# A change to a kernel

A Trainium2 kernel in raw Bass. Each change is traced through the code before it is run; then its result is given, and at the end why.

## The inputs

From the reference program:

~~~python
kernel_name = 'mk_adaln_d1_jaxref_r8_32c2e7'
~~~

The reference program's inputs, by name, type and shape:

~~~text
L0_attn_hidden_states: float32 [2, 1024, 256]
L0_attn_c_attn_w: float32 [256, 768]
L0_attn_c_attn_b: float32 [768]
L0_attn_c_proj_w: float32 [256, 256]
L0_attn_c_proj_b: float32 [256]
L0_attn_cam_gate: float32 [128]
L0_attn_cam_w0: float32 [1]
L0_attn_cam_w1: float32 [1]
L0_ffn_proj1: float32 [1024, 256]
L0_ffn_proj1_bias: float32 [1024]
L0_ffn_proj2: float32 [256, 1024]
L0_ffn_proj2_bias: float32 [256]
L0_ffn_gate_w: float32 [256, 8]
L0_c: float32 [2, 256]
L0_wmod: float32 [256, 1536]
~~~

## The kernel

This version passes the check below. Parts that the changes do not touch are left out, as marked.

~~~python
import concourse.bass as bass
from concourse import mybir
from contextlib import ExitStack
F32 = mybir.dt.float32
F32R = mybir.dt.float32r
ACT = mybir.ActivationFunctionType
ALU = mybir.AluOpType
AX = mybir.AxisListType
P = 128
B, S, E, H = 2, 1024, 256, 1024
DK = 128
EC, HC = E // P, H // P
T = S // P
HALF = 512
TH = HALF // P
QSCALE = 0.25
# ... lines 17 to 23 stand in the diff
    x_v = x.rearrange("b (t p) e -> p (b t) e", p=P)
    out_v = out.rearrange("b (t p) e -> p (b t) e", p=P)
    ctx = ExitStack()
    raw, raw_ffn = ExitStack(), ExitStack()
    with ctx:
        def sb(name, shape, dt=F32, scope=ctx):
            return scope.enter_context(nc.sbuf_tensor(name, shape, dt))
        def sem(name):
            return ctx.enter_context(nc.semaphore(name))
        x_all = sb("x_all", [P, B * T, E])
        ident = sb("ident", [P, P])
# ... lines 35 to 45 left out
        wqk_hi, wqk_lo = (sb(f"wqk_{n}", [P, EC, 2 * E], F32R) for n in ("hi", "lo"))
        wv_hi, wv_lo = (sb(f"wv_{n}", [P, EC, NV], F32R) for n in ("hi", "lo"))
        w1_hi, w1_lo = (sb(f"w1_{n}", [P, EC, H], F32R) for n in ("hi", "lo"))
        w2_hi, w2_lo = (sb(f"w2_{n}", [P, HC, E], F32R) for n in ("hi", "lo"))
# ... lines 50 to 52 left out
        rstd = sb("rstd", [P, T])
        xn = sb("xn", [P, TH, E])
        h32 = sb("h32", [P, 2, HALF])
# ... lines 56 to 65 stand in the diff
        with raw_ffn:
            w1_raw = sb("w1_raw", [P, EC, H], scope=raw_ffn)
            w2_raw = sb("w2_raw", [P, HC, E], scope=raw_ffn)
        ht_hi, ht_lo = (sb(f"ht_{n}", [P, EC, S], F32R) for n in ("hi", "lo"))
        with raw:
            wattn_raw = sb("wattn_raw", [P, EC, 3 * E], scope=raw)
            wvt_raw = sb("wvt_raw", [P, EC, E], scope=raw)
            wp_raw = sb("wp_raw", [P, EC, E], scope=raw)
# ... lines 74 to 78 left out
            wmod2_raw = sb("wmod2_raw", [P, EC, 4 * E], scope=raw)
        pt_hi, pt_lo = (sb(f"pt_{n}", [P, 2, T, 2 * P], F32R) for n in ("hi", "lo"))
        gt_hi, gt_lo = (a[:, :, :, :].rearrange("p a t n -> p (a t n)")
                        .rearrange("p (h n) -> p h n", n=HALF) for a in (pt_hi, pt_lo))
        s_ps = [ctx.enter_context(nc.psum_tensor(f"s_ps{i}", [P, 2 * HALF], F32)) for i in range(2)]
        t_ps = [ctx.enter_context(nc.psum_tensor(f"t_ps{i}", [P, HALF], F32)) for i in range(2)]
        a_ps = [ctx.enter_context(nc.psum_tensor(f"a_ps{i}", [P, HALF], F32)) for i in range(2)]
        def s_bank(k):
# ... lines 87 to 92 stand in the diff
        x_in = [sem(f"x_in{i}") for i in range(2 * B)]
        const_ready, ident_ready, bias_ready, lw_ready, exps_ready, plus1_ready, recip_ready, sct_ready, silu_ready, \
            mod1_psum, mod2_psum, mod_copied, mod_ready, gate_psum, gate_copied, gates_spread, gate_abs, gate_sign, gates_ready, \
            wvp_psum, row_psum, row_added, const_other, consts_ready, wqk_hi_ready, wqk_lo_ready, \
            wv_hi_ready, wv_lo_ready, wffn_hi, wffn_lo = (
                sem(n) for n in ("const_ready", "ident_ready", "bias_ready", "lw_ready", "exps_ready", "plus1_ready",
                                 "recip_ready", "sct_ready", "silu_ready", "mod1_psum", "mod2_psum", "mod_copied",
                                 "mod_ready", "gate_psum", "gate_copied", "gates_spread", "gate_abs", "gate_sign", "gates_ready",
# ... lines 101 to 103 left out
        def lsem(name, n):
            s = sem(name)
            per[s] = n
            return s
# ... lines 108 to 113 left out
        h32_ready = lsem("h32_ready", 8)
# ... lines 115 to 117 left out
        qk32_ready = lsem("qk32_ready", 8)
        qkhi_ready = lsem("qkhi_ready", 8)
        qklo_ready = lsem("qklo_ready", 8)
# ... lines 121 to 134 stand in the diff
        qphi_ready = lsem("qphi_ready", T // 2)
        qplo_ready = lsem("qplo_ready", T // 2)
        pv_psum = lsem("pv_psum", T)
# ... lines 138 to 149 left out
        def wait(eng, s, it, k):
            assert 1 <= k <= per[s]
            eng.wait_ge(s, it * per[s] + k)
        def mm3(o, st_hi, st_lo, mv_hi, mv_lo, first=True, last=True):
            nc.tensor.matmul(o, st_hi, mv_hi, start=first, stop=False)
            nc.tensor.matmul(o, st_hi, mv_lo, start=False, stop=False)
            return nc.tensor.matmul(o, st_lo, mv_hi, start=False, stop=last)
        def fillers(b, s):
# ... lines 158 to 170 stand in the diff
        T_JOBS = []
        for b in range(B):
            if b == 0:
                T_JOBS += [(0, "mod", 0)]
# ... lines 175 to 182 stand in the diff
            return t_ps[T_JOBS.index((b, kind, k)) % 2]
        def read_out(jobs, signals, job):
            n = jobs.index(job)
            if n < 2:
                return None
            b, kind, k = jobs[n - 2]
            s = signals[kind]
# ... lines 190 to 194 left out
        def add_result(eng, e, b, t):
# ... lines 196 to 198 left out
            e.tensor_tensor(xt, xt, o1[:, t % 2, :], ALU.add).then_inc(y_ready, 1)
# ... lines 200 to 202 left out
        def _(sp):
# ... lines 204 to 209 left out
            sp.dma_start(wmod1_raw[:, :, :], wm[:, :, 0:2 * E]).then_inc(wmod1_in, 16)
            sp.dma_start(wattn_raw[:, :, 0:2 * E], wa[:, :, 0:2 * E]).then_inc(wqk_in, 16)
# ... lines 212 to 214 left out
            sp.dma_start(wattn_raw[:, :, 2 * E:3 * E], wa[:, :, 2 * E:3 * E]).then_inc(wv_in, 16)
            sp.dma_start(wmod2_raw[:, :, :], wm[:, :, 2 * E:6 * E]).then_inc(wmod2_in, 16)
# ... lines 217 to 233 left out
        def _(pool):
            G = nc.gpsimd
            G.memset(ident[:, :], 0.0).then_inc(const_ready, 1)
            G.memset(minus_half[:, :], -0.5).then_inc(const_ready, 1)
            pool.wait_ge(const_ready, 2)
            G.affine_select(out=ident[:, :], in_=ident[:, :], compare_op=ALU.not_equal, fill=1.0,
                            base=0, pattern=[[-1, P]], channel_multiplier=1).then_inc(ident_ready, 1)
            def inv_std(b, n):
                h = slice((n % 2) * TH, (n % 2 + 1) * TH)
                wait(pool, ve_ready, b, n + 1)
                G.tensor_tensor(rstd[:, h], ve[:, h], minus_half[:, :], ALU.pow).then_inc(rstd_ready, 1)
            def divide_by_sum(b, u):
                wait(pool, rinv_ready, b, u + 1)
                G.tensor_scalar(prob[:, u % 3, :], prob[:, u % 3, :], rinv[:, u:u + 1], 1.0,
                                ALU.mult, ALU.mult).then_inc(pnorm_ready, 1)
            def split_ffn(n):
                src, hi, lo, arrived = (w1_raw, w1_hi, w1_lo, w1_in) if n < 4 else (w2_raw, w2_hi, w2_lo, w2_in)
                src, hi, lo = (a[:, :, :].rearrange("p c n -> p (c n)")[:, (n % 4) * HALF:(n % 4 + 1) * HALF]
                               for a in (src, hi, lo))
                pool.wait_ge(arrived, 16)
                G.tensor_scalar(hi, src, 1.0, 1.0, ALU.mult, ALU.mult).then_inc(wffn_hi, 1)
                pool.wait_ge(wffn_hi, n + 1)
                G.tensor_tensor(lo, src, f(hi), ALU.subtract).then_inc(wffn_lo, 1)
            def attn_const(b, t):
                pool.wait_ge(consts_ready, 1)
                wait(pool, xn_ready, b, 1 + t // TH)
                xt = x_all[:, b * T + t, :]
                G.tensor_tensor(xt, xt, consts[:, b, 0, :], ALU.add).then_inc(xc_ready, 1)
            def attn_residual(b, t):
                wait(pool, o1_ready, b, t + 1)
                wait(pool, xc_ready, b, t + 1)
                xt = x_all[:, b * T + t, :]
                G.tensor_tensor(xt, xt, o1[:, t % 2, :], ALU.add).then_inc(x2_ready, 1)
            def gelu_high(b, n):
                wait(pool, gelu_ready, b, n + 1)
                G.tensor_scalar(gt_hi[:, n % HC, :], f32s[:, n % 3, :], 1.0, 1.0, ALU.mult, ALU.mult)\
                    .then_inc(ghi_ready, 1)
            def ffn_const(b, t):
                wait(pool, xn_ready, b, 3 + t // TH)
# ... lines 273 to 296 stand in the diff
                    if n == 0:
                        attn_residual(b, 7)
                    if n == 2:
                        inv_std(b, 3)
# ... lines 301 to 313 left out
        def _(act):
            A = nc.scalar.activation
            act.wait_ge(cols_in, 16)
            A(exps[:, 0:EC * B], cols_sb[:, C_CT:C_CT + EC * B], ACT.Exp, scale=-1.0).then_inc(exps_ready, 1)
            act.wait_ge(lw_ready, 1)
            A(exps[:, EC * B:EC * B + 1], lw_arg[:, :], ACT.Exp, scale=-1.0).then_inc(exps_ready, 1)
            act.wait_ge(wqk_in, 16)
            A(wqk_hi[:, :, :], wattn_raw[:, :, 0:2 * E], ACT.Copy).then_inc(wqk_hi_ready, 1)
            def affine(b, r):
# ... lines 323 to 327 left out
                A(h32[:, r % 2, :], t_bank(b, "h", r)[:, :], ACT.Identity,
                  scale=modc[:, b, v + 2:v + 3], bias=modc[:, b, v:v + 1]).then_inc(h32_ready, 1)
            def qk_bias(b, j):
                m, h = QK_JOBS[j]
                wait(act, qk_psum, b, j + 1)
                if j >= 3:
                    wait(act, qklo_ready, b, j - 2)
                src = s_bank(j) if j < 4 else a_bank(b, "qk", j)[:, :]
                if m < 2:
                    a = A(f32s[:, j % 3, :], src, ACT.Identity, scale=QSCALE, bias=bq_scaled[:, m:m + 1])
                else:
                    a = A(f32s[:, j % 3, :], src, ACT.Identity, bias=cols_sb[:, C_BK + m - 2:C_BK + m - 1])
# ... lines 340 to 346 stand in the diff
                    if b == 0 and u == 0:
                        act.wait_ge(wv_lo_ready, 1)
                    A(pt_hi[:, (u // 2) % 2, 4 * g:4 * g + 4, (u % 2) * P:(u % 2 + 1) * P],
                      t_bank(b, "p", 2 * u + g)[:, :].rearrange("p (t n) -> p t n", n=P),
                      ACT.Copy).then_inc(pthi_ready, 1)
            def softmax_exp(b, u):
                wait(act, nmax_ready, b, u + 1)
                if u >= 3:
# ... lines 355 to 360 stand in the diff
                    wait(act, qplo_ready, b, p - 1)
                A(th[:, p % 2, :], a_bank(b, "ctx", p)[:, 0:2 * P], ACT.Tanh,
                  scale=cols_sb[:, C_GATE:C_GATE + 1], bias=gate_bias[:, :]).then_inc(tanh_ready, 1)
            def double_gates():
                act.wait_ge(gate_psum, 1)
                for g in range(B):
                    last = A(gates[own_half(g), g, :, :], a_bank(0, "gate", 0)[own_half(g), :]
                             .rearrange("p (v n) -> p v n", v=2), ACT.Copy, scale=2.0)
                last.then_inc(gate_copied, 1)
# ... lines 370 to 377 left out
            for b in range(B):
                if b == 0:
                    act.wait_ge(wv_in, 16)
                    A(wv_hi[:, :, 0:DK], wattn_raw[:, :, 2 * E:2 * E + DK], ACT.Copy)
                    act.wait_ge(wvp_psum, 1)
                    A(wv_hi[:, :, DK:NV], a_bank(0, "wvp", 0)[:, :].rearrange("p (c n) -> p c n", c=EC), ACT.Copy)\
                        .then_inc(wv_hi_ready, 1)
                    affine(0, 2)
                    affine(0, 3)
                for j in range(4):
# ... lines 388 to 409 stand in the diff
                    gelu(b, n)
                affine(b, 6)
# ... lines 412 to 421 left out
        def _(dve):
            V = nc.vector
            dve.wait_ge(cols_in, 16)
            V.tensor_scalar(lw_arg[:, :], cols_sb[:, C_W1:C_W1 + 1], DEPTH, cols_sb[:, C_W0:C_W0 + 1],
                            ALU.mult, ALU.add).then_inc(lw_ready, 1)
            V.tensor_scalar(bq_scaled[:, :], cols_sb[:, C_BQ:C_BQ + 2], QSCALE, None, ALU.mult)
            V.tensor_tensor(gate_bias[:, :], cols_sb[:, C_BVC:C_BVC + 1], cols_sb[:, C_GATE:C_GATE + 1], ALU.mult)
            V.tensor_copy(bvb[:, :, :], cols_sb[:, C_BV:C_BV + 2].rearrange("p (c a) -> p c a", a=1)
                          .to_broadcast([P, EC, P])).then_inc(bias_ready, 1)
            dve.wait_ge(exps_ready, 2)
            V.tensor_scalar(exps[:, :], exps[:, :], 1.0, None, ALU.add).then_inc(plus1_ready, 1)
            dve.wait_ge(plus1_ready, 1)
            V.reciprocal(exps[:, :], exps[:, :]).then_inc(recip_ready, 1)
# ... lines 435 to 439 left out
            V.tensor_copy(scb[:, :, :, :].rearrange("p c b n -> p (c b) n"),
                          sct[:, :, :].rearrange("p c b -> p (c b)").rearrange("p (m a) -> p m a", a=1)
                          .to_broadcast([P, EC * B, P // B])).then_inc(silu_ready, 1)
            def norm_stats(b, n):
# ... lines 444 to 446 left out
                for t in range(h * TH, (h + 1) * TH):
                    if n >= 2:
                        wait(dve, x2_ready, b, t + 1)
                    last = V.bn_stats(bst[:, t, :], x_all[:, b * T + t, :])
                last.then_inc(bst_ready, 1)
                wait(dve, bst_ready, b, n + 1)
                for t in range(h * TH, (h + 1) * TH):
                    last = V.bn_aggr(mv[:, t, :], bst[:, t, :])
                last.then_inc(mv_ready, 1)
# ... lines 456 to 458 left out
            def norm_apply(b, n):
                h = n % 2
                wait(dve, rstd_ready, b, n + 1)
                if n or b:
                    dve.wait_ge(ht_psum, b * 8 + 2 * n)
                for t in range(TH):
                    j = h * TH + t
                    last = V.tensor_scalar(xn[:, t, :], x_all[:, b * T + j, :], mv[:, j, 0:1], rstd[:, j:j + 1],
                                           ALU.subtract, ALU.mult)
                last.then_inc(xn_ready, 1)
            def h_split(b, r):
                h, c = (r // 2) % 2, r % 2
                wait(dve, h32_ready, b, r + 1)
# ... lines 472 to 474 left out
                V.tensor_copy(ht_hi[dst], h32[:, r % 2, :]).then_inc(hhi_ready, 1)
                wait(dve, hhi_ready, b, r + 1)
                V.tensor_tensor(ht_lo[dst], h32[:, r % 2, :], f(ht_hi[dst]), ALU.subtract).then_inc(hlo_ready, 1)
            def qk_split(b, j):
                m, h = QK_JOBS[j]
                hi, lo = (q_hi, q_lo) if m < 2 else (k_hi, k_lo)
                dst = (slice(None), m % 2, slice(h * HALF, (h + 1) * HALF))
                wait(dve, qk32_ready, b, j + 1)
                V.tensor_copy(hi[dst], f32s[:, j % 3, :]).then_inc(qkhi_ready, 1)
                wait(dve, qkhi_ready, b, j + 1)
# ... lines 485 to 491 stand in the diff
                t = th[:, p % 2, :]
                wait(dve, tanh_ready, b, p + 1)
                V.scalar_tensor_tensor(t, t, lw_scaled[:, :], f(q_lo[dst]), ALU.mult, ALU.add).then_inc(qcam_ready, 1)
                wait(dve, qcam_ready, b, 2 * p + 1)
                V.tensor_tensor(t, t, f(q_hi[dst]), ALU.add).then_inc(qcam_ready, 1)
                wait(dve, qcam_ready, b, 2 * p + 2)
                V.tensor_copy(q_hi[dst], t).then_inc(qphi_ready, 1)
                wait(dve, qphi_ready, b, p + 1)
                V.tensor_tensor(q_lo[dst], t, f(q_hi[dst]), ALU.subtract).then_inc(qplo_ready, 1)
            def prob_low(b, u):
                for g in range(2):
                    wait(dve, pthi_ready, b, 2 * u + g + 1)
                    dst = (slice(None), (u // 2) % 2, slice(4 * g, 4 * g + 4), slice((u % 2) * P, (u % 2 + 1) * P))
                    V.tensor_tensor(pt_lo[dst], t_bank(b, "p", 2 * u + g)[:, :].rearrange("p (t n) -> p t n", n=P),
                                    f(pt_hi[dst]), ALU.subtract).then_inc(ptlo_ready, 1)
            def row_max(b, u):
                wait(dve, s_psum, b, u + 1)
                V.tensor_reduce(nmax[:, u:u + 1], s_ps[u % 2][:, :], AX.X, ALU.max, negate=True).then_inc(nmax_ready, 1)
# ... lines 510 to 522 stand in the diff
                if i >= 2:
                    wait(dve, y_ready, b, i - 1)
                else:
                    wait(dve, x2_ready, b, T - 1 + i)
                V.tensor_tensor(o1[:, i % 2, :], a_bank(b, "f2", i)[:, 0:E], gates[:, b, 1, :], ALU.mult)\
# ... lines 528 to 532 left out
            def mod_columns(n):
                dve.wait_ge((mod1_psum, mod2_psum)[n], 1)
                V.tensor_copy(modc[:, :, 4 * n:4 * n + 4],
                              t_bank(0, "mod", n)[:, 0:8].rearrange("p (b v) -> p b v", b=B)).then_inc(mod_copied, 1)
                dve.wait_ge(mod_copied, n + 1)
                c = modc[:, :, 4 * n + 2:4 * n + 4]
                V.tensor_scalar(c, c, 1.0, None, ALU.add).then_inc(mod_ready, 1)
            def finish_gates():
# ... lines 541 to 543 left out
                V.scalar_tensor_tensor(tmp, g2, -1.0, g2, ALU.mult, ALU.max).then_inc(gate_abs, 1)
                dve.wait_ge(gate_abs, 1)
                V.tensor_scalar(g2, g2, 0.0, -0.5, ALU.is_ge, ALU.add).then_inc(gate_sign, 1)
                dve.wait_ge(gate_sign, 1)
                V.scalar_tensor_tensor(g2, tmp, 0.5, g2, ALU.max, ALU.mult).then_inc(gates_ready, 1)
            def finish_consts():
                dve.wait_ge(row_added, 1)
                dve.wait_ge(gates_ready, 1)
                V.tensor_tensor(consts[:, 1, :, :], consts[:, 0, :, :], gates[:, 1, :, :], ALU.mult).then_inc(const_other, 1)
                dve.wait_ge(const_other, 1)
                V.tensor_tensor(consts[:, 0, :, :], consts[:, 0, :, :], gates[:, 0, :, :], ALU.mult).then_inc(consts_ready, 1)
# ... lines 555 to 561 left out
            for b in range(B):
                if b == 0:
                    dve.wait_ge(wv_hi_ready, 1)
                    V.tensor_tensor(wv_lo[:, :, 0:DK], wattn_raw[:, :, 2 * E:2 * E + DK], f(wv_hi[:, :, 0:DK]), ALU.subtract)
                    V.tensor_tensor(wv_lo[:, :, DK:NV], a_bank(0, "wvp", 0)[:, :].rearrange("p (c n) -> p c n", c=EC),
                                    f(wv_hi[:, :, DK:NV]), ALU.subtract).then_inc(wv_lo_ready, 1)
                    h_split(0, 2)
                    h_split(0, 3)
                for j in range(4):
# ... lines 571 to 590 stand in the diff
                            if kind == "qk":
                                qk_split(b, k)
                            if kind == "ctx":
                                q_update(b, k)
                            if kind == "mod":
                                mod_columns(k)
                            if kind == "row":
                                dve.wait_ge(rows_in, 16)
# ... lines 599 to 612 stand in the diff
                    if n == 0:
                        norm_stats(b, 3)
                    if n == 3:
                        norm_apply(b, 3)
# ... lines 617 to 642 left out
        def _(pe):
            M = nc.tensor.matmul
# ... lines 645 to 647 left out
            def t_free(b, kind, k):
                if (w := read_out(T_JOBS, T_READ_OUT, (b, kind, k))) is not None:
                    pe.wait_ge(*w)
            def modulation(n):
# ... lines 652 to 655 left out
                for v in range(4):
                    w, col = (wmod1_raw, v * P) if n == 0 else (wmod2_raw, E + v * P)
                    for k in range(EC):
                        last = M(o[:, :, v], w[:, k, col:col + P], sct[:, k, :], start=k == 0, stop=k == EC - 1)
                last.then_inc((mod1_psum, mod2_psum)[n], 1)
            def gate_rows():
# ... lines 662 to 664 left out
                for v, col in enumerate((0, 3 * E)):
                    for k in range(EC):
                        last = M(a_bank(0, "gate", 0)[:, v * E:(v + 1) * E],
                                 scb[:, k, :, :].rearrange("p b n -> p (b n)"), wmod2_raw[:, k, col:col + E],
                                 start=k == 0, stop=k == EC - 1)
                last.then_inc(gate_psum, 1)
            def fold_projection():
# ... lines 672 to 674 left out
                for m in range(EC):
                    for k in range(EC):
                        last = M(o[:, m * E:(m + 1) * E], wvt_raw[:, k, m * P:(m + 1) * P], wp_raw[:, k, :],
                                 start=k == 0, stop=k == EC - 1)
                last.then_inc(wvp_psum, 1)
            def bias_row():
                pe.wait_ge(bias_ready, 1)
                a_free(0, "row", 0)
                for k in range(EC):
                    last = M(a_bank(0, "row", 0)[:, 0:E], bvb[:, k, :], wp_raw[:, k, :], start=k == 0, stop=k == EC - 1)
                last.then_inc(row_psum, 1)
            def h_transpose(b, r):
# ... lines 687 to 689 left out
                for t in range(TH):
                    last = nc.tensor.transpose(t_bank(b, "h", r)[:, t * P:(t + 1) * P], xn[:, t, c * P:(c + 1) * P],
                                               ident[:, :])
                last.then_inc(ht_psum, 1)
            def qk_project(b, j):
# ... lines 695 to 704 left out
                for k in range(EC):
                    last = mm3(o, wqk_hi[:, k, m * P:(m + 1) * P], wqk_lo[:, k, m * P:(m + 1) * P],
                               ht_hi[:, k, n], ht_lo[:, k, n], k == 0, k == EC - 1)
                last.then_inc(qk_psum, 1)
            def v_project(b, t):
# ... lines 710 to 712 left out
                for k in range(EC):
                    last = mm3(a_bank(b, "v", t)[:, 0:NV], ht_hi[:, k, n], ht_lo[:, k, n], wv_hi[:, k, :],
                               wv_lo[:, k, :], k == 0, k == EC - 1)
                last.then_inc(v_psum, 1)
            def scores(b, u):
                n = slice((u % T) * P, (u % T + 1) * P)
                if u == 0:
                    wait(pe, qklo_ready, b, 3)
                if u == 2:
                    wait(pe, qklo_ready, b, 4)
                if u == 1:
# ... lines 724 to 742 stand in the diff
                        c = (4 * g + t) * P
                        last = nc.tensor.transpose(t_bank(b, "p", 2 * u + g)[:, t * P:(t + 1) * P],
                                                   prob[:, u % 3, c:c + P], ident[:, :])
                    last.then_inc(t_psum, 1)
            def cam_context(b, p):
                if p == 0:
                    wait(pe, vlo_ready, b, T)
# ... lines 750 to 773 stand in the diff
                for k in range(EC):
                    last = mm3(s_bank(n % 4), w1_hi[:, k, c * P:(c + 1) * P], w1_lo[:, k, c * P:(c + 1) * P],
                               ht_hi[:, k, tokens], ht_lo[:, k, tokens], k == 0, k == EC - 1)
                last.then_inc(f1_psum, 1)
            def ffn_down(b, i):
                a_free(b, "f2", i)
                n = slice((i % TH) * P, (i % TH + 1) * P)
                for c in range(HC):
                    if i % TH == 0:
                        wait(pe, glo_ready, b, (i // TH) * HC + c + 1)
                    last = mm3(a_bank(b, "f2", i)[:, 0:E], gt_hi[:, c, n], gt_lo[:, c, n], w2_hi[:, c, :],
                               w2_lo[:, c, :], c == 0, c == HC - 1)
                last.then_inc(f2_psum, 1)
# ... lines 787 to 795 left out
            for b in range(B):
                for j in range(1 if b == 0 else 0, 4):
                    qk_project(b, j)
                    if b == 0 and j == 1:
# ... lines 800 to 811 stand in the diff
                            if kind == "qk":
                                qk_project(b, k)
                            if kind == "ctx":
                                cam_context(b, k)
                            if kind == "mod":
                                modulation(k)
                            if kind == "gate":
# ... lines 819 to 828 stand in the diff
                for n in range(HC):
                    ffn_up(b, n)
                h_transpose(b, 6)
# ... lines 832 to 857 left out
        np.broadcast_to(np.asarray(L0_attn_cam_w0), (P, 1)), np.broadcast_to(np.asarray(L0_attn_cam_w1), (P, 1))], axis=1)
# ... lines 859 to 877 left out
~~~

## The check

Each version is built for the chip and then run in the instruction-level simulator with its race detector on. The run must end, and the outputs must be finite and agree with the reference within bounds. A version can fail by a data race, a semaphore race, a deadlock, NaN or inf, wrong values, a read of memory that it has not written, or a refusal by the build. The simulator fills memory that was never written with NaN and refuses most reads of bytes that still belong to an earlier tile. The race detector takes semaphore waits and drains, with what follows from them, as order. Queue order serves between TensorE's matmuls and transposes, except in the row-tile case below; on another engine it does not order a compute instruction's write after an earlier compute instruction's read, whatever the distance. It also counts as data races, when nothing orders them, two engines on one PSUM bank and 32-partition quadrant, reads included; two matmuls from different row tiles of one tiling mode into one bank and quadrant; and two Pool instructions in which different Q7 cores both read or both write the same 16 partitions, the cores being counted from each operand's start partition. A wait on an engine's compute instruction covers its earlier compute instructions. Most reads of SBUF or PSUM bytes last written under another tensor's name are refused, padding included.

## Change 1, to the kernel above

~~~diff
--- before.py
+++ after.py
@@ -17,7 +17,9 @@
 EPS = 1e-5
 DEPTH = 0.5
 NV = DK + E
-UNITS = 2 * T
+NVS = NV + 2
+BLOCKS = T // 2
+QB = 2 * P
 C_CT, C_BQ, C_BK, C_BVC, C_BV, C_GATE, C_B1, C_W0, C_W1 = 0, 4, 6, 8, 9, 11, 12, 20, 21
 NCOLS = 22
 def adaln_block_kernel(nc, x, cols, wmod, w_attn, wv_t, wp, rows, w1_t, w2_t, out):
@@ -56,10 +58,13 @@
         f32s = sb("f32s", [P, 3, HALF])
         q_hi, q_lo = (sb(f"q_{n}", [P, EC, S], F32R) for n in ("hi", "lo"))
         k_hi, k_lo = (sb(f"k_{n}", [P, EC, S], F32R) for n in ("hi", "lo"))
-        v_hi, v_lo = (sb(f"v_{n}", [P, T, NV], F32R) for n in ("hi", "lo"))
-        nmax = sb("nmax", [P, UNITS])
-        rsum = sb("rsum", [P, UNITS])
-        rinv = sb("rinv", [P, UNITS])
+        v_hi = sb("v_hi", [P, T, NVS], F32R)
+        v_lo = sb("v_lo", [P, T, NV], F32R)
+        nmax = sb("nmax", [P, T])
+        nmax_st = sb("nmax_st", [P, 2, 2])
+        rsum = sb("rsum", [P, T])
+        rinv = sb("rinv", [P, T])
+        rinv_st = sb("rinv_st", [P, T])
         th = sb("th", [P, 2, 2 * P])
         o1 = sb("o1", [P, 2, E])
         prob = sb("prob", [P, 3, S])
@@ -87,6 +92,15 @@
             return s_ps[k // 2][:, (k % 2) * HALF:(k % 2 + 1) * HALF]
         def f(ap):
             return ap.bitcast(F32)
+        est = prob[:, 0:2, :].rearrange("p a n -> p (a n)")
+        def est_bank(j):
+            return est[:, j * HALF:(j + 1) * HALF]
+        def m2_of(i):
+            return f32s[:, i % 2, :]
+        def nmb_of(i):
+            return f32s[:, 2, (i % 2) * QB:(i % 2 + 1) * QB]
+        def pt_bank(a, i, j):
+            return a[:, i % 2, 2 * j:2 * j + 2, :].rearrange("p c n -> p (c n)")
         cols_in, wmod1_in, wmod2_in, wqk_in, wv_in, wvt_in, wp_in, rows_in, w1_in, w2_in = (
             sem(n) for n in ("cols_in", "wmod1_in", "wmod2_in", "wqk_in", "wv_in", "wvt_in", "wp_in", "rows_in",
                              "w1_in", "w2_in"))
@@ -121,14 +135,26 @@
         v_psum = lsem("v_psum", T)
         vhi_ready = lsem("vhi_ready", T)
         vlo_ready = lsem("vlo_ready", T)
-        s_psum = lsem("s_psum", UNITS)
-        nmax_ready = lsem("nmax_ready", UNITS)
-        exp_ready = lsem("exp_ready", UNITS)
-        rinv_ready = lsem("rinv_ready", UNITS)
+        s_psum = lsem("s_psum", T)
+        nmax_ready = lsem("nmax_ready", T)
+        exp_ready = lsem("exp_ready", T)
+        rinv_ready = lsem("rinv_ready", T)
         pnorm_ready = lsem("pnorm_ready", T)
-        t_psum = lsem("t_psum", 2 * UNITS)
-        pthi_ready = lsem("pthi_ready", 2 * UNITS)
-        ptlo_ready = lsem("ptlo_ready", 2 * UNITS)
+        t_psum = lsem("t_psum", 2 * T)
+        pthi_ready = lsem("pthi_ready", 2 * T)
+        ptlo_ready = lsem("ptlo_ready", 2 * T)
+        st_psum = lsem("st_psum", 4 * BLOCKS)
+        m2_copied = lsem("m2_copied", BLOCKS)
+        m2_ready = lsem("m2_ready", 3 * BLOCKS)
+        m2t_psum = lsem("m2t_psum", BLOCKS)
+        nmst_ready = lsem("nmst_ready", BLOCKS)
+        nmb_psum = lsem("nmb_psum", BLOCKS)
+        nmb_ready = lsem("nmb_ready", BLOCKS)
+        shift_ready = lsem("shift_ready", 4 * BLOCKS)
+        est_ready = lsem("est_ready", 4 * BLOCKS)
+        sthi_ready = lsem("sthi_ready", 4 * BLOCKS)
+        stlo_ready = lsem("stlo_ready", 4 * BLOCKS)
+        rinvst_ready = lsem("rinvst_ready", T)
         ctx_psum = lsem("ctx_psum", T // 2)
         tanh_ready = lsem("tanh_ready", T // 2)
         qcam_ready = lsem("qcam_ready", T)
@@ -158,13 +184,14 @@
             prep = {0: [("gate", 0)], 1: [("mod", 1)], 2: [("row", 0)]} if b == 0 else {}
             work = {0: [("v", 3)], 1: [("v", 4)], 2: [("v", 5)], 3: [("v", 6), ("qk", 4)], 4: [("v", 7), ("qk", 5)],
                     5: [("qk", 6)], 6: [("qk", 7)]}
-            late = {5 + 2 * p: [("ctx", p)] for p in range(T // 2)}
+            late = {5: [("ctx", 0)], 7: [("ctx", 1)]}
             return work.get(s, []) + prep.get(s, []) + late.get(s, [])
         A_JOBS = [(0, "wvp", 0)]
         for b in range(B):
             A_JOBS += [(b, "v", t) for t in range(3)]
-            for s in range(UNITS):
+            for s in range(T):
                 A_JOBS += [(b, *job) for job in fillers(b, s) if job[0] != "mod"]
+            A_JOBS += [(b, "ctx", 2), (b, "ctx", 3)]
             A_JOBS += [(b, "pv", i) for i in range(T)] + [(b, "f2", t) for t in range(T)]
         A_READ_OUT = {"v": vlo_ready, "qk": qk32_ready, "ctx": tanh_ready, "pv": o1_ready, "f2": t2_ready,
                       "wvp": wv_lo_ready, "gate": gate_copied, "row": row_added}
@@ -175,8 +202,10 @@
             T_JOBS += [(b, "h", r) for r in range(4)]
             if b == 0:
                 T_JOBS += [(0, "mod", 1)]
-            T_JOBS += [(b, "p", n) for n in range(2 * UNITS)] + [(b, "h", r) for r in range(4, 8)]
-        T_READ_OUT = {"h": h32_ready, "p": ptlo_ready, "mod": mod_copied}
+            T_JOBS += [(b, "p", n) for n in range(2 * T)]
+            T_JOBS += [(b, kind, i) for i in range(BLOCKS) for kind in ("m2t", "nmb")]
+            T_JOBS += [(b, "h", r) for r in range(4, 8)]
+        T_READ_OUT = {"h": h32_ready, "p": ptlo_ready, "mod": mod_copied, "m2t": nmst_ready, "nmb": nmb_ready}
         def a_bank(b, kind, k):
             return a_ps[A_JOBS.index((b, kind, k)) % 2]
         def t_bank(b, kind, k):
@@ -273,24 +302,26 @@
                 xt = x_all[:, b * T + t, :]
                 G.tensor_tensor(xt, xt, consts[:, b, 1, :], ALU.add).then_inc(x2c_ready, 1)
             inv_std(0, 0)
+            G.memset(f(v_hi[:, :, NV:NV + 1]), 1.0).then_inc(const_ready, 1)
+            G.memset(f(v_hi[:, :, NV + 1:NVS]), 0.0).then_inc(const_ready, 1)
             pool.wait_ge(wqk_hi_ready, 1)
             G.tensor_tensor(wqk_lo[:, :, :], wattn_raw[:, :, 0:2 * E], f(wqk_hi[:, :, :]), ALU.subtract)\
                 .then_inc(wqk_lo_ready, 1)
             inv_std(0, 1)
             for b in range(B):
-                for s in range(UNITS):
-                    if s < T:
-                        divide_by_sum(b, s)
-                    if b == 0 and s >= T:
-                        split_ffn(s - T)
-                    if s >= 10:
-                        attn_const(b, s - 10)
-                    if s >= 11:
-                        attn_residual(b, s - 11)
-                attn_const(b, 6)
-                inv_std(b, 2)
-                attn_residual(b, 5)
-                attn_const(b, 7)
+                for s in range(T):
+                    divide_by_sum(b, s)
+                for i in range(BLOCKS):
+                    if b == 0:
+                        split_ffn(2 * i)
+                        split_ffn(2 * i + 1)
+                    attn_const(b, 2 * i)
+                    attn_const(b, 2 * i + 1)
+                    if i:
+                        attn_residual(b, 2 * i - 2)
+                        attn_residual(b, 2 * i - 1)
+                    if i == 2:
+                        inv_std(b, 2)
                 attn_residual(b, 6)
                 for n in range(HC):
                     gelu_high(b, n)
@@ -340,7 +371,7 @@
                 a.then_inc(qk32_ready, 1)
             def v_high(b, t):
                 wait(act, v_psum, b, t + 1)
-                A(v_hi[:, t, :], a_bank(b, "v", t)[:, 0:NV], ACT.Copy).then_inc(vhi_ready, 1)
+                A(v_hi[:, t, 0:NV], a_bank(b, "v", t)[:, 0:NV], ACT.Copy).then_inc(vhi_ready, 1)
             def prob_high(b, u):
                 for g in range(2):
                     wait(act, t_psum, b, 2 * u + g + 1)
@@ -355,6 +386,22 @@
                     wait(act, t_psum, b, 2 * (u - 2))
                 A(prob[:, u % 3, :], s_ps[u % 2][:, :], ACT.Exp, bias=nmax[:, u:u + 1],
                   accum_out=rsum[:, u:u + 1]).then_inc(exp_ready, 1)
+            def copy_first_bank(b, i):
+                wait(act, st_psum, b, 4 * i + 1)
+                if b == 0 and i == 0:
+                    act.wait_ge(gates_ready, 1)
+                A(m2_of(i), s_bank(0), ACT.Copy).then_inc(m2_copied, 1)
+            def copy_shift(b, i):
+                wait(act, nmb_psum, b, i + 1)
+                A(nmb_of(i), t_bank(b, "nmb", i)[:, 0:QB], ACT.Copy).then_inc(nmb_ready, 1)
+            def exp_block(b, i):
+                for j in range(4):
+                    wait(act, shift_ready, b, 4 * i + j + 1)
+                    A(est_bank(j), est_bank(j), ACT.Exp).then_inc(est_ready, 1)
+                    if j == 0 and i >= 2:
+                        wait(act, pv_psum, b, 2 * (i - 1))
+                    wait(act, est_ready, b, 4 * i + j + 1)
+                    A(pt_bank(pt_hi, i, j), est_bank(j), ACT.Copy).then_inc(sthi_ready, 1)
             def cam_tanh(b, p):
                 wait(act, ctx_psum, b, p + 1)
                 if p >= 2:
@@ -388,22 +435,32 @@
                     qk_bias(b, j)
                     if j >= 1:
                         v_high(b, j - 1)
-                for s in range(UNITS + 2):
+                for s in range(T):
                     if s >= 2:
                         prob_high(b, s - 2)
                     if s < 2:
                         v_high(b, 3 + s)
-                    if s < UNITS:
-                        softmax_exp(b, s)
-                        for kind, k in fillers(b, s):
-                            if kind == "v" and s >= 2:
-                                v_high(b, k)
-                            if kind == "qk":
-                                qk_bias(b, k)
-                            if kind == "ctx":
-                                cam_tanh(b, k)
-                            if kind == "gate":
-                                double_gates()
+                    softmax_exp(b, s)
+                    for kind, k in fillers(b, s):
+                        if kind == "v" and s >= 2:
+                            v_high(b, k)
+                        if kind == "qk":
+                            qk_bias(b, k)
+                        if kind == "ctx":
+                            cam_tanh(b, k)
+                        if kind == "gate":
+                            double_gates()
+                prob_high(b, T - 2)
+                copy_first_bank(b, 0)
+                prob_high(b, T - 1)
+                copy_shift(b, 0)
+                cam_tanh(b, 2)
+                cam_tanh(b, 3)
+                for i in range(BLOCKS):
+                    if i:
+                        copy_first_bank(b, i)
+                        copy_shift(b, i)
+                    exp_block(b, i)
                 affine(b, 4)
                 affine(b, 5)
                 for n in range(HC):
@@ -485,7 +542,7 @@
                 V.tensor_tensor(lo[dst], f32s[:, j % 3, :], f(hi[dst]), ALU.subtract).then_inc(qklo_ready, 1)
             def v_low(b, t):
                 wait(dve, vhi_ready, b, t + 1)
-                V.tensor_tensor(v_lo[:, t, :], a_bank(b, "v", t)[:, 0:NV], f(v_hi[:, t, :]), ALU.subtract)\
+                V.tensor_tensor(v_lo[:, t, :], a_bank(b, "v", t)[:, 0:NV], f(v_hi[:, t, 0:NV]), ALU.subtract)\
                     .then_inc(vlo_ready, 1)
             def q_update(b, p):
                 dst = (slice(None), 0, slice(2 * P * p, 2 * P * (p + 1)))
@@ -510,13 +567,38 @@
             def row_recip(b, u):
                 wait(dve, exp_ready, b, u + 1)
                 V.reciprocal(rinv[:, u:u + 1], rsum[:, u:u + 1]).then_inc(rinv_ready, 1)
+            def block_max(b, i):
+                m2 = m2_of(i)
+                wait(dve, m2_copied, b, i + 1)
+                for j in range(1, 4):
+                    wait(dve, st_psum, b, 4 * i + j + 1)
+                    if j > 1:
+                        wait(dve, m2_ready, b, 3 * i + j - 1)
+                    V.tensor_tensor(m2, s_bank(j), m2, ALU.max).then_inc(m2_ready, 1)
+            def block_shift(b, i):
+                wait(dve, m2t_psum, b, i + 1)
+                V.tensor_reduce(nmax_st[:, i % 2, :], t_bank(b, "m2t", i)[:, :].rearrange("p (a n) -> p a n", n=QB),
+                                AX.X, ALU.max, negate=True).then_inc(nmst_ready, 1)
+            def block_subtract(b, i):
+                wait(dve, nmb_ready, b, i + 1)
+                nmb = nmb_of(i).rearrange("p (a n) -> p a n", a=1).to_broadcast([P, 2, QB])
+                for j in range(4):
+                    V.tensor_tensor(est_bank(j).rearrange("p (c n) -> p c n", n=QB),
+                                    s_bank(j).rearrange("p (c n) -> p c n", n=QB), nmb, ALU.add).then_inc(shift_ready, 1)
+            def block_low(b, i):
+                for j in range(4):
+                    wait(dve, sthi_ready, b, 4 * i + j + 1)
+                    V.tensor_tensor(pt_bank(pt_lo, i, j), est_bank(j), f(pt_bank(pt_hi, i, j)), ALU.subtract)\
+                        .then_inc(stlo_ready, 1)
             def attn_gated(b, i):
                 wait(dve, pv_psum, b, i + 1)
+                V.reciprocal(rinv_st[:, i:i + 1], a_bank(b, "pv", i)[:, E:E + 1]).then_inc(rinvst_ready, 1)
+                wait(dve, rinvst_ready, b, i + 1)
                 if i >= 2:
                     wait(dve, x2_ready, b, i - 1)
                 elif b:
                     wait(dve, y_ready, b - 1, T - 1 + i)
-                V.scalar_tensor_tensor(o1[:, i % 2, :], a_bank(b, "pv", i)[:, 0:E], rinv[:, T + i:T + i + 1],
+                V.scalar_tensor_tensor(o1[:, i % 2, :], a_bank(b, "pv", i)[:, 0:E], rinv_st[:, i:i + 1],
                                        gates[:, b, 0, :], ALU.mult, ALU.mult).then_inc(o1_ready, 1)
             def ffn_gated(b, i):
                 wait(dve, f2_psum, b, i + 1)
@@ -571,20 +653,14 @@
                     qk_split(b, j)
                     if j >= 1:
                         v_low(b, j - 1)
-                for s in range(UNITS + 2):
-                    if s < UNITS:
-                        row_max(b, s)
+                for s in range(T):
+                    row_max(b, s)
                     if s < 2:
                         v_low(b, 3 + s)
                     if s >= 2:
                         prob_low(b, s - 2)
-                    if s < UNITS:
-                        row_recip(b, s)
-                    if s == UNITS:
-                        norm_apply(b, 2)
-                    if s >= T + 3:
-                        attn_gated(b, s - T - 3)
-                    if s < UNITS:
+                    row_recip(b, s)
+                    if s < T:
                         for kind, k in fillers(b, s):
                             if kind == "v" and s >= 2:
                                 v_low(b, k)
@@ -599,14 +675,31 @@
                                 dve.wait_ge(row_psum, 1)
                                 V.tensor_tensor(consts[:, 0, 0, :], a_bank(0, "row", 0)[:, 0:E], consts[:, 0, 0, :],
                                                 ALU.add).then_inc(row_added, 1)
-                    if b == 0 and s == 8:
+                    if b == 0 and s == 4:
                         finish_gates()
-                    if b == 0 and s == 10:
+                    if b == 0 and s == 6:
                         finish_consts()
-                    if s == UNITS - 1:
+                prob_low(b, T - 2)
+                block_max(b, 0)
+                prob_low(b, T - 1)
+                block_shift(b, 0)
+                q_update(b, 2)
+                block_subtract(b, 0)
+                block_low(b, 0)
+                q_update(b, 3)
+                for i in range(1, BLOCKS):
+                    block_max(b, i)
+                    attn_gated(b, 2 * i - 2)
+                    block_shift(b, i)
+                    block_subtract(b, i)
+                    attn_gated(b, 2 * i - 1)
+                    if i == 3:
                         norm_stats(b, 2)
+                    block_low(b, i)
+                norm_apply(b, 2)
                 h_split(b, 4)
                 h_split(b, 5)
+                attn_gated(b, T - 2)
                 attn_gated(b, T - 1)
                 for n in range(HC):
                     gelu_low(b, n)
@@ -724,19 +817,44 @@
                     wait(pe, qk32_ready, b, 4)
                 if u >= 2:
                     wait(pe, exp_ready, b, u - 1)
-                if u == T:
-                    wait(pe, qklo_ready, b, 8)
-                if u >= T and u % 2 == 0:
-                    wait(pe, qplo_ready, b, (u - T) // 2 + 1)
-                chunks = 1 if u < T else EC
                 for g in range(2):
                     keys = slice(g * HALF, (g + 1) * HALF)
-                    for k in range(chunks):
-                        last = mm3(s_ps[u % 2][:, keys], q_hi[:, k, n], q_lo[:, k, n], k_hi[:, k, keys],
-                                   k_lo[:, k, keys], k == 0, k == chunks - 1)
+                    last = mm3(s_ps[u % 2][:, keys], q_hi[:, 0, n], q_lo[:, 0, n], k_hi[:, 0, keys],
+                               k_lo[:, 0, keys])
                 last.then_inc(s_psum, 1)
+            def key_scores(b, i):
+                wait(pe, qplo_ready, b, i + 1)
+                if i == 0:
+                    wait(pe, qklo_ready, b, 8)
+                n = slice(i * QB, (i + 1) * QB)
+                for j in range(4):
+                    if i == 0 and j % 2 == 0:
+                        wait(pe, exp_ready, b, T - 1 + j // 2)
+                    if i:
+                        wait(pe, shift_ready, b, 4 * (i - 1) + j + 1)
+                    for c in range(2):
+                        keys = slice((2 * j + c) * P, (2 * j + c + 1) * P)
+                        for k in range(EC):
+                            last = mm3(s_bank(j)[:, c * QB:(c + 1) * QB], k_hi[:, k, keys], k_lo[:, k, keys],
+                                       q_hi[:, k, n], q_lo[:, k, n], k == 0, k == EC - 1)
+                    last.then_inc(st_psum, 1)
+            def transpose_max(b, i):
+                wait(pe, m2_ready, b, 3 * i + 3)
+                t_free(b, "m2t", i)
+                for a in range(2):
+                    for c in range(2):
+                        last = nc.tensor.transpose(t_bank(b, "m2t", i)[:, (2 * a + c) * P:(2 * a + c + 1) * P],
+                                                   m2_of(i)[:, c * QB + a * P:c * QB + (a + 1) * P], ident[:, :])
+                last.then_inc(m2t_psum, 1)
+            def spread_max(b, i):
+                wait(pe, nmst_ready, b, i + 1)
+                t_free(b, "nmb", i)
+                for a in range(2):
+                    last = nc.tensor.transpose(t_bank(b, "nmb", i)[:, a * P:(a + 1) * P],
+                                               nmax_st[:, i % 2, a:a + 1].to_broadcast([P, P]), ident[:, :])
+                last.then_inc(nmb_psum, 1)
             def transpose_probs(b, u):
-                wait(pe, pnorm_ready if u < T else exp_ready, b, u + 1)
+                wait(pe, pnorm_ready, b, u + 1)
                 for g in range(2):
                     t_free(b, "p", 2 * u + g)
                     for t in range(4):
@@ -750,24 +868,36 @@
                 wait(pe, ptlo_ready, b, 4 * p + 4)
                 a_free(b, "ctx", p)
                 for t in range(T):
+                    if p == 2 and t == 3:
+                        spread_max(b, 0)
                     last = mm3(a_bank(b, "ctx", p)[:, 0:2 * P], v_hi[:, t, 0:DK], v_lo[:, t, 0:DK],
                                pt_hi[:, p % 2, t, :], pt_lo[:, p % 2, t, :], t == 0, t == T - 1)
                 last.then_inc(ctx_psum, 1)
             def attend(b, i):
-                u = T + i
-                wait(pe, ptlo_ready, b, 2 * u + 2)
+                n = slice((i % 2) * P, (i % 2 + 1) * P)
+                blk = i // 2
                 a_free(b, "pv", i)
-                n = slice((u % 2) * P, (u % 2 + 1) * P)
+                if i == 0:
+                    pe.wait_ge(const_ready, 4)
+                o = a_bank(b, "pv", i)
                 for t in range(T):
-                    last = mm3(a_bank(b, "pv", i)[:, 0:E], pt_hi[:, (u // 2) % 2, t, n], pt_lo[:, (u // 2) % 2, t, n],
-                               v_hi[:, t, DK:NV], v_lo[:, t, DK:NV], t == 0, t == T - 1)
+                    if i % 2 == 0 and t % 2 == 0:
+                        wait(pe, stlo_ready, b, 4 * blk + t // 2 + 1)
+                    if i % 2 == 0 and blk < BLOCKS - 1 and t == 3:
+                        transpose_max(b, blk + 1)
+                    if i % 2 == 0 and blk < BLOCKS - 1 and t == 7:
+                        spread_max(b, blk + 1)
+                    hi, lo = pt_hi[:, blk % 2, t, n], pt_lo[:, blk % 2, t, n]
+                    nc.tensor.matmul(o[:, 0:E + 2], hi, v_hi[:, t, DK:NVS], start=t == 0, stop=False)
+                    nc.tensor.matmul(o[:, 0:E], hi, v_lo[:, t, DK:NV], start=False, stop=False)
+                    last = nc.tensor.matmul(o[:, 0:E + 2], lo, v_hi[:, t, DK:NVS], start=False, stop=t == T - 1)
                 last.then_inc(pv_psum, 1)
             def ffn_up(b, n):
                 h, c = n // HC, n % HC
                 if c == 0:
                     wait(pe, hlo_ready, b, 6 + 2 * h)
                 if n < 4:
-                    wait(pe, exp_ready, b, UNITS - 1 + n // 2)
+                    wait(pe, shift_ready, b, 4 * (BLOCKS - 1) + n + 1)
                 else:
                     wait(pe, gelu_ready, b, n - 3)
                 tokens = slice(h * HALF, (h + 1) * HALF)
@@ -800,12 +930,11 @@
                         pe.wait_ge(wv_lo_ready, 1)
                     if j >= 1:
                         v_project(b, j - 1)
-                for s in range(UNITS + 2):
-                    if s < UNITS:
-                        scores(b, s)
+                for s in range(T):
+                    scores(b, s)
                     if s >= 2:
                         transpose_probs(b, s - 2)
-                    if s < UNITS:
+                    if s < T:
                         for kind, k in fillers(b, s):
                             if kind == "v":
                                 v_project(b, k)
@@ -819,10 +948,19 @@
                                 gate_rows()
                             if kind == "row":
                                 bias_row()
-                    if s >= T + 3:
-                        attend(b, s - T - 3)
+                transpose_probs(b, T - 2)
+                key_scores(b, 0)
+                transpose_probs(b, T - 1)
+                transpose_max(b, 0)
+                cam_context(b, 2)
+                cam_context(b, 3)
+                for i in range(1, BLOCKS):
+                    key_scores(b, i)
+                    attend(b, 2 * i - 2)
+                    attend(b, 2 * i - 1)
                 h_transpose(b, 4)
                 h_transpose(b, 5)
+                attend(b, T - 2)
                 attend(b, T - 1)
                 if b == 0:
                     pe.wait_ge(wffn_lo, 8)
~~~

### Trace

1. Hunks in order, what each alters.
 - Constants: UNITS goes; NVS = 386, BLOCKS = 4, QB = 256 come.
 - SBUF: v_hi widens to NVS; nmax, rsum and rinv shrink to T; nmax_st and rinv_st are new.
 - Views: est over prob slots 0 and 1, m2_of over f32s slots 0 and 1, nmb_of over f32s slot 2, pt_bank over pt_hi/pt_lo.
 - Semaphores: st_psum, shift_ready, est_ready, sthi_ready and stlo_ready (16 each), m2_ready (12), m2_copied, m2t_psum, nmst_ready, nmb_psum and nmb_ready (4 each), rinvst_ready (8).
 - Job lists: ctx 2 and 3 move after the loop; T_JOBS gains m2t and nmb, alternating the two t_ps banks.
 - Pool: two memsets of v_hi columns 384 and 385; reordered residual work.
 - ACT: copy_first_bank, copy_shift, exp_block, new order.
 - DVE: block_max, block_shift, block_subtract, block_low; attn_gated divides by column E of the pv bank; new order.
 - PE: scores on chunk 0 only; key_scores, transpose_max, spread_max; attend rewritten; new order.

2. SBUF space: v_hi grows by 8*2*4 = 64 bytes a partition, nmax_st and rinv_st add 48, and three tensors lose 32 each. Net growth is 16 bytes before padding, so no sum is needed.

3. Does removing the waits in `scores` expose s_ps? For `key_scores(b, 0)`, j = 0 waits exp_ready 7 (u = 6, s_ps[0]) and j = 2 waits exp_ready 8 (u = 7, s_ps[1]). Exp of u itself waits nmax_ready, so row_max has read too. For later blocks `wait(pe, shift_ready, b, 4 * (i - 1) + j + 1)` frees bank j. Each s_bank is one 2 KiB bank. The c = 1 group starts after c = 0 has finished, and a start flag clears bits, not data, as the Trainium skill's PSUM page states. This closes.

4. Is pt slot reuse still ordered for u = 4 and u = 6? ACT waits t_psum for u = 4, whose transposes PE issues at s = 6, after cam_context(0) at s = 5. For u = 6 the transposes follow the loop, after cam_context(1) at s = 7. TensorE matmuls complete in program order by the tensor engine page, so the increment covers the ctx reads.

5. f32s as m2 and nmb. Slot 0 was last read by qk_split(6), slot 1 by qk_split(7), slot 2 by qk_split(5). ACT's copy_first_bank(0) waits st_psum 1, and PE reached it after `wait(pe, qklo_ready, b, 8)`. The location of tmp in finish_gates is left out; ACT waits gates_ready before writing m2. block_max has one PSUM input and one SBUF input, and waits m2_ready 3i+1 and 3i+2 before j = 2 and j = 3.

6. Shift arithmetic: bank j holds keys (2j+c)*128+p against 256 queries. The transposes put m2's column c*256+a*128+q into partition q, column (2a+c)*128+p. The view with n = 256 takes the maximum over both c for each a. spread_max transposes a broadcast column, giving every partition the row of negated maxima. The shift is right, and it cancels in the quotient anyway.

7. First block, run by hand, b = 0.
 - PE: transposes of u = 6, key_scores(0) (qplo_ready 1 from q_update(0) at s = 5), transposes of u = 7, transpose_max(0) (m2_ready 3), cam_context(2) with spread_max(0) at t = 3, cam_context(3).
 - ACT: prob_high(6), copy_first_bank(0), prob_high(7), copy_shift(0), cam_tanh(2), cam_tanh(3), exp_block(0).
 - DVE: prob_low(6), block_max(0), prob_low(7), block_shift(0), q_update(2), block_subtract(0), block_low(0), q_update(3).
 - spread_max(0) needs nmst_ready 1; DVE reaches block_shift(0) with nothing from ctx 2 before it. cam_tanh(3) needs ctx_psum 4 and qplo_ready 2, both reachable. block_low(0) needs ACT's sthi, which follows cam_tanh(3). No cycle here.

8. est in block 0: prob slots 0 and 1 were read by the PE transposes of u = 6 and 7. block_subtract waits nmb_ready 1, from a PE transpose later than both. pt slot 0 is rewritten by exp_block(0) after ACT has waited ctx_psum 4. Closed by that wait.

9. Second block, i = 1, the two orders side by side.
 - PE: `key_scores(b, i)`, then `attend(b, 2 * i - 2)`, which is attend(0). Inside it blk = 0: at t = 3 transpose_max(1), which waits m2_ready 6; at t = 7 `spread_max(b, blk + 1)`, which is spread_max(1) and begins `wait(pe, nmst_ready, b, i + 1)`, that is nmst_ready ≥ 2.
 - `last.then_inc(pv_psum, 1)` of attend(0) sits after the t = 7 matmuls, so after that wait.
 - DVE: `block_max(b, i)`, `attn_gated(b, 2 * i - 2)`, `block_shift(b, i)`. attn_gated(0) begins `wait(dve, pv_psum, b, i + 1)`, that is pv_psum ≥ 1.
 Who raises nmst_ready to 2? Only `block_shift(b, 1)`, on DVE, behind attn_gated(0).

10. Can either side move on? At that time nmst_ready is 1 (block 0) and pv_psum is 0. DVE blocks on pv_psum 1, which only attend(0)'s end gives. PE blocks at t = 7 on nmst_ready 2, which only DVE gives afterwards. No other engine increments either semaphore in the printed lines. Before the cycle both sides do arrive: key_scores(1) needs qplo_ready 2 and shift_ready 1 to 4; ACT's copy_first_bank(1) gives m2_copied 2; block_max(1) reaches m2_ready 6; attend(0) receives stlo_ready 1 to 4 from block_low(0), already ahead on DVE. ACT then waits in copy_shift(1) for nmb_psum 2. The cycle does not depend on timing.

11. Remaining places. WAR of block_subtract(i) on est after block_low(i-1) would be covered through stlo_ready, spread_max and nmb_ready. The rinv_st read has its rinvst_ready wait. The v_hi memsets are awaited through `pe.wait_ge(const_ready, 4)`, and columns 384 and 385 are disjoint from v_high's write of 0:NV. They are written through an F32 view of an F32R tensor; the Trainium skill does not say whether the build objects, so nothing is rested on it. The 258-column output fits one bank.

12. Weighing: no race or unwritten read was found before block 1. The certain fault is the PE–DVE cycle at i = 1 of batch 0: spread_max(1) inside attend(0) waits for block_shift(1), which stands behind attn_gated(0), which waits for attend(0). The forecast is a deadlock.

Verdict before the run: it deadlocks (chance of passing: 2 in 100).

### Result

The version deadlocked.

~~~text
DeadlockException: Deadlock detected!
simulate(): machine quiescent with 29 timeline(s) still parked — deadlock:
  core 0 I-1237: parked on SemWait { wait: SyncWait { sync_type: semaphore, id: 185, ant_name: Some("pv_psum"), wait_mode: sem_ge_imm, wait_value: Some(1), wait_reg: None }, receive_overhead_ns: 7 }
  core 0 I-165: parked on SemWait { wait: SyncWait { sync_type: semaphore, id: 186, ant_name: Some("o1_ready"), wait_mode: sem_ge_imm, wait_value: Some(1), wait_reg: None }, receive_overhead_ns: 8 }
  core 0 I-2486: parked on SemWait { wait: SyncWait { sync_type: semaphore, id: 172, ant_name: Some("nmst_ready"), wait_mode: sem_ge_imm, wait_value: Some(2), wait_reg: None }, receive_overhead_ns: 12 }
[cut]
~~~

## Trying a fix

Steps 9 and 10 found this fault. I-1237, parked on pv_psum 1, is DVE in attn_gated(0); I-2486, parked on nmst_ready 2, is PE in spread_max(1); I-165, on o1_ready 1, is Pool's attn_residual(0), a follower. The message is cut. block_shift must precede the first attn_gated.

~~~diff
--- before.py
+++ after.py
@@ -690,6 +690,6 @@
                 for i in range(1, BLOCKS):
                     block_max(b, i)
+                    block_shift(b, i)
                     attn_gated(b, 2 * i - 2)
-                    block_shift(b, i)
                     block_subtract(b, i)
                     attn_gated(b, 2 * i - 1)
~~~

block_shift(i) needs only transpose_max(i), at t = 3 of attend(2i-2), so spread_max at t = 7 is served in all three iterations. Pool's inv_std(2) is also fed: norm_stats(2) needs x2_ready 4, reached before it. The est reuse stays ordered through stlo_ready, spread_max and nmb_ready. The deadlock could have hidden a race or wrong values. Chance of passing: 77 in 100.

The patched version passed the check.

The run confirms that every engine finishes and the outputs agree; the patched version was not run on a chip. The patch cures the fault. It gives up starting `attn_gated(b, 2 * i - 2)` before `block_shift(b, i)`. "block_shift must precede the first attn_gated" is too strong: calling `spread_max` on PE after that `attend` has raised pv_psum would also break the cycle.

## Why change 1 failed

The deciding rule comes from the code: each engine's list is in order, and a wait holds back everything behind it. The Trainium skill's page on debugging hangs names an unsatisfiable set of semaphore waits as a cause of hangs, so a chip would hang too (not run). Before the change, `attend` called no other block's work; it waited on ptlo_ready and a free bank, and these were served without needing that `attend` to finish.

The trace in hindsight. Steps 9 and 10 decided it, and they hold. The trace did not follow Pool's `attn_residual(b, 0)`. Step 5 left the place of `tmp` open because its lines are left out; the patched version passed with the race detector on, so no race showed there. Step 11 rested nothing on whether the build accepts the memsets through an F32 view of an F32R tensor; the simulator ran, so the build accepted them.

To carry over. When a change nests one block's work inside another block's accumulation on PE, list every wait inside it before the final increment, and check that the instruction which satisfies each one does not stand behind a wait for that increment, directly or through other engines.
